# A change to a kernel

A Trainium2 kernel in Tile for eight cores. Each change is traced through the code before it is run; then its result is given, and at the end why.

## The kernel

This version passes the check below. Parts that the changes do not touch are left out, as marked.

~~~python
import math
import numpy as np
import ml_dtypes
import concourse.bass as bass
from concourse import mybir
ACT = mybir.ActivationFunctionType
ALU = mybir.AluOpType
AX = mybir.AxisListType
F32 = mybir.dt.float32
F16 = mybir.dt.float16
BF = mybir.dt.bfloat16
I32 = mybir.dt.int32
LAMBDA_INIT = 0.8 - 0.6 * math.exp(-0.3 * 4)
RMS_EPS = float(np.finfo(np.float32).eps)
# ... lines 15 to 17 left out
def input_shard_spec():
    return {
        "L0_attn_x": (("core_a", "core_b"), None, None),
        "L0_ffn_w_gate": (ALL, None),
        "L0_ffn_w_up": (ALL, None),
        "L0_ffn_w_down": (ALL, None),
        "L1_ffn_w1": (ALL, None, None),
        "L1_ffn_w3": (ALL, None, None),
        "L1_ffn_w2": (ALL, None, None),
    }
def _tables():
    inv_freq = 1.0 / 10000.0 ** (np.arange(0, 8, 2, dtype=np.float32) / 8)
    fr = np.outer(np.arange(1024, dtype=np.float32), inv_freq)
    cos, sin = np.cos(fr), np.sin(fr)
    dyn = np.zeros((2, 128, 12 * 128 + 128 + 64), np.float16)
    p = np.arange(128)
    for h in range(2):
        own = np.where(p < 64, 2 * p + h, 2 * (p - 64) + 1 - h)
        for j in range(4):
            for s in range(3):
                tok = (2 * j + s) * 128 + own if s < 2 else 2 * (128 * j + p) + h
                b = (3 * j + s) * 64
                dyn[h, :, b : b + 64] = np.tile(np.repeat(cos[tok], 4, axis=1), (1, 4))
                dyn[h, :, 768 + b : 832 + b] = np.tile(np.repeat(sin[tok], 4, axis=1), (1, 4))
        dyn[h, own, 1536 + p] = 1.0
        q = 2 * np.arange(64) + h
        dyn[h, :, 1664:1728] = np.where(own[:, None] <= q[None, :], 0.0, -30000.0)
    return dyn
def kernel(tc, ins, outs):
    nc = tc.nc
    V, S, T, P = nc.vector, nc.scalar, nc.tensor, nc.gpsimd
    I = ins
    out = outs[0]
    dyn_d = nc.inline_tensor(_tables(), name="dyn_tab")
    stat = np.zeros((128, 128 + 4 + 128), np.float32)
    stat[:, :128] = np.eye(128)
    pp_ = np.arange(128)
    for i in range(4):
# ... lines 56 to 63 stand in the diff
        wk = es.enter_context(tc.sbuf_pool(name="work", bufs=2))
# ... lines 65 to 71 stand in the diff
        def wt(shape, dt, name, bufs=None):
            return wk.tile(shape, dt, name=name, tag=name, **({"bufs": bufs} if bufs else {}))
# ... lines 74 to 79 stand in the diff
            if op1 is None:
                E.tensor_scalar(out=out, in0=a, scalar1=s1, scalar2=None, op0=op0)
            else:
                E.tensor_scalar(out=out, in0=a, scalar1=s1, scalar2=s2, op0=op0, op1=op1)
        def stt(out, a, s, b, op0, op1, acc=None):
            V.scalar_tensor_tensor(out=out, in0=a, scalar=s, in1=b, op0=op0, op1=op1, accum_out=acc)
        def rsqrt(dst, x, n, iters=2, tag="rs"):
            y = wt([128, n], I32, tag + "y")
            a = wt([128, n], F32, tag + "a")
            ts(V, y[:], x.bitcast(I32), 1, ALU.logical_shift_right)
            ts(V, y[:], y[:], -1.0, ALU.mult, RSQRT_MAGIC, ALU.add)
            yf = y[:].bitcast(F32)
            for it in range(iters):
                tt(V, a[:], yf, yf)
                stt(a[:], a[:], -0.5, x, ALU.mult, ALU.mult)
                stt(dst if it == iters - 1 else yf, a[:], 1.5, yf, ALU.add, ALU.mult)
        x = I["L0_attn_x"]
# ... lines 97 to 155 stand in the diff
                V.bn_stats(out=st[:, k, :], in_=src(k))
            v2 = wt([128, n], F32, tag + "v", 1)
            if n <= 3:
                ag = wt([128, n, 2], F32, tag + "ag", 1)
                for k in range(n):
                    V.bn_aggr(out=ag[:, k, :], in_=st[:, k, :])
                V.tensor_copy(out=mu, in_=ag[:, :, 0])
                ts(V, v2[:], ag[:, :, 1], 1e-5, ALU.add)
            else:
                me, mo = st[:, :, 1], st[:, :, 4]
                d = wt([128, n], F32, tag + "d", 1)
                tt(V, mu, me, mo, ALU.add)
                ts(V, mu, mu, 0.5, ALU.mult)
                tt(V, d[:], me, mo, ALU.subtract)
                tt(V, v2[:], st[:, :, 2], st[:, :, 5], ALU.add)
                tt(V, d[:], d[:], d[:])
                ts(V, v2[:], v2[:], 1.0 / 128, ALU.mult, 1e-5, ALU.add)
                stt(v2[:], d[:], 0.25, v2[:], ALU.mult, ALU.add)
            rsqrt(rstd, v2[:], n, 2, tag + "r")
        xn = ct([128, 8, 128], F16, "xn")
        mu = ct([128, 8], F32, "mu")
        rs = ct([128, 8], F32, "rs")
        def ln_keys(lo, hi):
            layernorm_stats(lambda k: xk[:, lo + k, :], hi - lo, mu[:, lo:hi], rs[:, lo:hi], f"ln{lo}")
            for k in range(lo, hi):
# ... lines 181 to 208 stand in the diff
        vp = ct([128, 8, 8, 17], F16, "vp")
        P.memset(vp[:], 1.0)
        def chunk(j):
            t = pm([128, 2, 128], F16)
# ... lines 213 to 226 stand in the diff
            sq = wt([128, 3, 128], F32, "sq")
            S.copy(qk[:], qk_ps[:])
            S.activation(sq[:], qk_ps[:], ACT.Square)
            S.copy(vp[:, 2 * j : 2 * j + 2, :, 0:16], v_ps[:].rearrange("p k (h e) -> p k h e", e=16))
            yield
            ss = wt([128, 3, 16], F32, "ss")
            V.tensor_reduce(out=ss[:], in_=sq[:].rearrange("p s (g d i) -> p (s g) i d", d=8, i=4), axis=AX.X, op=ALU.add)
            ts(V, ss[:], ss[:], 0.125, ALU.mult, RMS_EPS, ALU.add)
            rih = wt([128, 12, 4], F16, "rih")
            rsqrt(rih[:].rearrange("p a b -> p (a b)"), ss[:].rearrange("p s h -> p (s h)"), 48, 2, "rq")
            yield
            qg = qk[:].rearrange("p s (g d i) -> p (s g) d i", d=8, i=4)
            tt(V, qg, qg, rih[:].unsqueeze(2).to_broadcast([128, 12, 8, 4]))
            cosb = dyn[:, 192 * j : 192 * j + 192].rearrange("p (a c) -> p a c", c=16)
            sinb = dyn[:, 768 + 192 * j : 960 + 192 * j].rearrange("p (a c) -> p a c", c=16)
            qv = qk[:].rearrange("p s (g t c) -> p (s g) t c", t=2, c=16)
            ra = wt([128, 12, 2, 16], F16, "ra")
            rb = wt([128, 12, 2, 16], F16, "rb")
            tt(V, ra[:], qv, cosb.unsqueeze(2).to_broadcast([128, 12, 2, 16]))
            tt(V, rb[:, :, 0, :], qv[:, :, 1, :], sinb)
            tt(V, rb[:, :, 1, :], qv[:, :, 0, :], sinb)
            y = wt([128, 12, 2, 16], F16, "yr")
            tt(V, y[:, :, 0, :], ra[:, :, 0, :], rb[:, :, 0, :], ALU.add)
            tt(V, y[:, :, 1, :], ra[:, :, 1, :], rb[:, :, 1, :], ALU.subtract)
# ... lines 251 to 257 stand in the diff
        def attention(j):
            o = psO.tile([128, 272], F32, name=f"o{j}", tag="o")
            for kb in range(2 * j + 2):
                half = kb == 2 * j + 1
                w = 64 if half else 128
                pt = pts.tile([128, 16, 128], F16, name=f"pt{j}_{kb}", tag="pt")
                for hf in range(2):
                    s = psS.tile([128, 2, 512], F32, name=f"s{j}_{kb}_{hf}", tag="s")
                    for gg in range(2):
                        g = 2 * hf + gg
                        T.matmul(s[:, gg, 0 : 4 * w], lhsT=kT[32 * g : 32 * g + 32, kb, :],
# ... lines 269 to 275 stand in the diff
                for sh in range(16):
                    T.matmul(o[128 - w : 128, 17 * sh : 17 * sh + 17], lhsT=pt[:, sh, 0:w], rhs=vp[:, kb, sh // 2, :],
                             start=kb == 0 and sh == 0, stop=kb == 2 * j + 1 and sh == 15, skip_group_check=True)
                yield
            o3 = o[:].rearrange("p (s e) -> p s e", e=17)
            rl = wt([128, 16], F32, "rl")
            V.reciprocal(rl[:], o3[:, :, 16])
            tt(V, rl[:], rl[:], lamv[:].rearrange("p a b -> p (a b)"))
# ... lines 284 to 307 stand in the diff
        rsq = ct([128, 4], F32, "rsq")
        xnq = ct([128, 4, 128], F32, "xnq")
        xqq = ct([128, 4, 128], F32, "xqq")
        def ffn_in():
            layernorm_stats(lambda k: xq[:, k, :], 4, muq[:], rsq[:], "lq")
            yield
            for j in range(4):
# ... lines 315 to 346 stand in the diff
            yield
        x1 = ct([128, 4, 128], F32, "x1")
        def finish0(j):
            E = V if j == 3 else P
            on = onorm[j]
            od = wt([128, 8, 16], F32, "od")
            ov = on[:].rearrange("p (a b) e -> p a b e", b=2)
            tt(E, od[:], ov[:, :, 0, :], ov[:, :, 1, :], ALU.add)
            sq = wt([128, 8, 16], F32, "osq")
            tt(E, sq[:], od[:], od[:])
            yield
            var = wt([128, 8], F32, "ovar")
            V.tensor_reduce(out=var[:], in_=sq[:], axis=AX.X, op=ALU.add)
            ts(V, var[:], var[:], 1.0 / 16, ALU.mult, 1e-5, ALU.add)
            rv = wt([128, 8], F32, "orv")
            rsqrt(rv[:], var[:], 8, 2, "ro")
            yield
# ... lines 364 to 370 stand in the diff
            sp = pm([128, 128], F32)
            T.matmul(sp[:], lhsT=oT[:], rhs=wprT[:], start=True, stop=True)
            sg = wt([128, 128], F32, "sg")
            stt(sg[:], sp[:], 0.25 * (1.0 - LAMBDA_INIT), g4[:, j, :], ALU.mult, ALU.mult)
            tt(E, x1[:, j, :], sg[:], xq[:, j, :], ALU.add)
            yield
        qnT = ct([128, 4, 128], F16, "qnT")
# ... lines 378 to 386 stand in the diff
            layernorm_stats(lambda k: x1[:, j, :], 1, mu1[:], rs1[:], "l1")
            xn1 = wt([128, 128], F16, "xn1")
# ... lines 389 to 395 stand in the diff
            lg = pm([128, 8], F32)
            T.matmul(lg[:], lhsT=xT, rhs=wgT[:], start=True, stop=True)
            l = wt([128, 8], F32, "lg")
            V.tensor_copy(out=l[:], in_=lg[:])
            m8 = wt([128, 8], F32, "m8")
            V.max(out=m8[:], in_=l[:])
            df = wt([128, 1], F32, "df")
            tt(V, df[:], m8[:, 0:1], m8[:, 1:2], ALU.subtract)
            th = wt([128, 1], F32, "thr")
            S.activation(th[:], df[:], ACT.Tanh, scale=0.5)
            wa = wt([128, 2], F32, "wa")
# ... lines 407 to 418 stand in the diff
            sq = wt([128, 2, 128], F32, "sq1")
            S.activation(sq[:], qkv[:, 0:2, :], ACT.Square)
            S.copy(v1[:, j, :], qkv[:, 2, :])
            ss = wt([128, 2, 16], F32, "ss1")
            V.tensor_reduce(out=ss[:], in_=sq[:].rearrange("p s (h d) -> p s h d", d=8), axis=AX.X, op=ALU.add)
            ts(V, ss[:], ss[:], 1e-24, ALU.max)
            ri = wt([128, 32], F32, "ri1")
            rsqrt(ri[:], ss[:].rearrange("p s h -> p (s h)"), 32, 2, "r1")
            yield
# ... lines 428 to 532 stand in the diff
        def gather(dst, src, pattern):
            with tc.collective(replica_groups=RG, shared_outs=[dst], sems=1) as cc:
                (recv,) = cc.sems
# ... lines 536 to 558 stand in the diff
                    pass
        def mix(main, fillers, per=1):
            f = (s_ for g in fillers for s_ in g)
            for _ in main:
                for _ in range(per):
                    next(f, None)
# ... lines 565 to 596 stand in the diff
        kpair = kev[:, bass.ds(b2, 2), :]
        tt(V, kvs[:], kpair[:, 0, :], kpair[:, 1, :], ALU.add)
        mp = pm([128, 128], F32)
        T.matmul(mp[:], lhsT=kvs[:], rhs=woTs[:], start=True, stop=True)
        M = ct([128, 128], F16, "M")
        V.tensor_copy(out=M[:], in_=mp[:])
        for hh in range(2):
            sp = pm([128, 2, 128], F32)
            for k in range(2):
                T.matmul(sp[:, k, :], lhsT=qnT[:, 2 * hh + k, :], rhs=M[:], start=True, stop=True)
            fo = ct([128, 2, 128], F32, f"fo{hh}")
            tt(V, fo[:], sp[:], gg1[:, 2 * hh : 2 * hh + 2, :])
            ob = ct([128, 2, 128], BF, f"ob{hh}")
# ... lines 610 to 617 stand in the diff
~~~

## The check

Each version is built for the chip and then run in the instruction-level simulator with its race detector on. The run must end, and the outputs must be finite and agree with the reference within bounds. A version can fail by a data race, a semaphore race, a deadlock, NaN or inf, wrong values, a read of memory that it has not written, or a refusal by the build. The simulator fills memory that was never written with NaN and refuses most reads of bytes that still belong to an earlier tile. Tile gives a tile its slot at its first write; tiles of one tag take their slots in the order in which the code first writes them, while other ready work may be reordered; a deadlock over slots is found when the kernel is built.

## Change 1, to the kernel above

~~~diff
--- before.py
+++ after.py
@@ -56,8 +56,8 @@
         stat[:, 128 + i] = (pp_ % 4 == i)
     stat[:, 132:260] = (pp_[:, None] // 8 == pp_[None, :] // 8)
     stat_d = nc.inline_tensor(stat, name="stat_tab")
-    idb_d = nc.inline_tensor(np.eye(128).astype(ml_dtypes.bfloat16), name="idb_tab")
-    idh_d = nc.inline_tensor(np.eye(128).astype(np.float16), name="idh_tab")
+    eyes = np.concatenate([np.eye(128).astype(ml_dtypes.bfloat16).view(np.float16), np.eye(128).astype(np.float16)], axis=1)
+    eyes_d = nc.inline_tensor(eyes, name="eye_tab")
     import contextlib
     with contextlib.ExitStack() as es:
         cp = es.enter_context(tc.sbuf_pool(name="const", bufs=1))
@@ -65,7 +65,8 @@
         pts = es.enter_context(tc.sbuf_pool(name="pts", bufs=3))
         psS = es.enter_context(tc.psum_pool(name="psS", bufs=2))
         psO = es.enter_context(tc.psum_pool(name="psO", bufs=1))
-        psM = es.enter_context(tc.psum_pool(name="psM", bufs=3))
+        psM = es.enter_context(tc.psum_pool(name="psM", bufs=2))
+        psF = es.enter_context(tc.psum_pool(name="psF", bufs=1))
         cnt = [0]
         def ct(shape, dt, name):
             return cp.tile(shape, dt, name=name)
@@ -74,6 +75,9 @@
         def pm(shape, dt):
             cnt[0] += 1
             return psM.tile(shape, dt, name=f"pm{cnt[0]}", tag="pm")
+        def pf(shape, dt):
+            cnt[0] += 1
+            return psF.tile(shape, dt, name=f"pf{cnt[0]}", tag="pf")
         def tt(E, out, a, b, op=ALU.mult):
             E.tensor_tensor(out=out, in0=a, in1=b, op=op)
         def ts(E, out, a, s1, op0, s2=None, op1=None):
@@ -97,59 +101,61 @@
         xk = ct([128, 8, 128], BF, "xk")
         xv = x[0].rearrange("(k p) c -> p k c", p=128)
         nc.sync.dma_start(out=xk[:, 0:2], in_=xv[:, 0:2])
-        nc.sync.dma_start(out=xk[:, 2:8], in_=xv[:, 2:8])
-        idb = ct([128, 128], BF, "idb")
-        nc.scalar.dma_start(out=idb[:], in_=idb_d[:, :])
+        eyes_t = ct([128, 256], F16, "eyes")
+        nc.scalar.dma_start(out=eyes_t[:], in_=eyes_d[:, :])
+        idb = eyes_t[:, 0:128].bitcast(BF)
+        idh = eyes_t[:, 128:256]
         wraw = {}
-        for n in ("Wq", "Wk", "Wv", "Wproj"):
-            t = ct([128, 128], BF, "raw_" + n)
-            nc.scalar.dma_start(out=t[:], in_=I["L0_attn_" + n][:, :])
-            wraw[n] = t
+        def load(E, key, src, shape=(128, 128)):
+            t = ct(list(shape), BF, "raw_" + key)
+            E.dma_start(out=t[:], in_=src)
+            wraw[key] = t
+        for n in ("Wv", "Wk", "Wq"):
+            load(nc.scalar, n, I["L0_attn_" + n][:, :])
+        warm = ct([128, 1], F32, "warm")
+        V.memset(warm[:], 0.0)
+        S.activation(warm[:], warm[:], ACT.Exp)
         hS = nc.sync.snap(nc.sync.partition_id() & 1)
         dyn = ct([128, 1728], F16, "dyn")
         dv = dyn_d[bass.ds(hS, 1)].rearrange("o p f -> (o p) f")
         nc.sync.dma_start(out=dyn[:, 1536:], in_=dv[:, 1536:])
+        nc.sync.dma_start(out=xk[:, 2:8], in_=xv[:, 2:8])
         nc.sync.dma_start(out=dyn[:, :1536], in_=dv[:, :1536])
-        idh = ct([128, 128], F16, "idh")
-        nc.scalar.dma_start(out=idh[:], in_=idh_d[:, :])
         stt_t = ct([128, 260], F32, "stat")
-        nc.scalar.dma_start(out=stt_t[:], in_=stat_d[:, :])
+        nc.sync.dma_start(out=stt_t[:], in_=stat_d[:, :])
         idf = stt_t[:, 0:128]
         mask4 = stt_t[:, 128:132]
         bdm = stt_t[:, 132:260]
         perm = dyn[:, 1536:1664]
         mbias = dyn[:, 1664:1728]
+        fw = ct([128, 176], BF, "fw")
+        P.memset(fw[:], 0.0)
+        nc.sync.dma_start(out=fw[0:44, 0:128], in_=I["L0_ffn_w_gate"][:, :])
+        nc.sync.dma_start(out=fw[44:88, 0:128], in_=I["L0_ffn_w_up"][:, :])
+        nc.sync.dma_start(out=fw[88:120, :], in_=I["L0_ffn_w_down"].rearrange("r (f c) -> (r f) c", f=2))
         xq = ct([128, 4, 128], BF, "xq")
         nc.sync.dma_start(
             out=xq[:],
             in_=x[0].rearrange("(j p two) c -> two p j c", two=2, p=128)[bass.ds(hS, 1)].rearrange("o p j c -> (o p) j c"),
         )
+        load(nc.sync, "Wproj", I["L0_attn_Wproj"][:, :])
         lamb = ct([128, 4, 8], BF, "lamb")
         for i, n in enumerate(("lq1", "lk1", "lq2", "lk2")):
             P.dma_start(out=lamb[:, i, :], in_=I["L0_attn_" + n][:].partition_broadcast(128))
+        m1 = ct([128, 2, 128], BF, "m1")
+        m3 = ct([128, 2, 128], BF, "m3")
+        m2 = ct([128, 256], BF, "m2")
+        nc.sync.dma_start(out=m1[:], in_=I["L1_ffn_w1"][0].rearrange("(c p) h -> p c h", p=128))
+        nc.sync.dma_start(out=m3[:], in_=I["L1_ffn_w3"][0].rearrange("(c p) h -> p c h", p=128))
+        nc.sync.dma_start(out=m2[:], in_=I["L1_ffn_w2"][0])
         for n in ("Wq", "Wk", "Wv", "Wo"):
-            t = ct([128, 128], BF, "raw1_" + n)
-            nc.scalar.dma_start(out=t[:], in_=I["L1_attn_" + n][:, :])
-            wraw["1" + n] = t
-        wgr = ct([8, 128], BF, "wgr")
-        nc.scalar.dma_start(out=wgr[:], in_=I["L1_ffn_wg"][:, :])
+            load(nc.sync, "1" + n, I["L1_attn_" + n][:, :])
+        load(nc.sync, "wg", I["L1_ffn_wg"][:, :], (8, 128))
         ncst = ct([128, 1], BF, "ncst")
         nc.sync.dma_start(
             out=ncst[:],
             in_=I["L1_attn_norm_const"].rearrange("a h b c -> h (a b c)").unsqueeze(1).to_broadcast([16, 8, 1]),
         )
-        m1 = ct([128, 2, 128], BF, "m1")
-        m3 = ct([128, 2, 128], BF, "m3")
-        m2 = ct([128, 256], BF, "m2")
-        P.dma_start(out=m1[:], in_=I["L1_ffn_w1"][0].rearrange("(c p) h -> p c h", p=128))
-        P.dma_start(out=m3[:], in_=I["L1_ffn_w3"][0].rearrange("(c p) h -> p c h", p=128))
-        P.dma_start(out=m2[:], in_=I["L1_ffn_w2"][0])
-        WB = 19
-        fw = ct([128, 304], BF, "fw")
-        P.memset(fw[:], 0.0)
-        P.dma_start(out=fw[0:44, 0:128], in_=I["L0_ffn_w_gate"][:, :])
-        P.dma_start(out=fw[64:108, 0:128], in_=I["L0_ffn_w_up"][:, :])
-        P.dma_start(out=fw[0:32, 128:304], in_=I["L0_ffn_w_down"].rearrange("r (f c) -> (r f) c", f=2))
         def layernorm_stats(src, n, mu, rstd, tag):
             st = wt([128, n, 6], F32, tag + "st", 1)
             for k in range(n):
@@ -181,28 +187,34 @@
                 ts(V, xn[:, k, :], xk[:, k, :], mu[:, k : k + 1], ALU.subtract, rs[:, k : k + 1], ALU.mult)
         ln_keys(0, 2)
         wqkvT = ct([128, 3, 128], F16, "wqkvT")
-        tp = pm([128, 4, 128], BF)
-        for i, n in enumerate(("Wq", "Wk", "Wv", "Wproj")):
-            T.transpose(tp[:, i, :], wraw[n][:], idb[:])
+        tv = pm([128, 128], BF)
+        T.transpose(tv[:], wraw["Wv"][:], idb)
+        tp = pm([128, 2, 128], BF)
+        for i, n in enumerate(("Wq", "Wk")):
+            T.transpose(tp[:, i, :], wraw[n][:], idb)
         for i in range(2):
             S.copy(wqkvT[:, i, :].rearrange("p (g d i) -> p g i d", d=8, i=4), tp[:, i, :].rearrange("p (g i d) -> p g i d", d=8, i=4))
+        wm = wt([128, 8], F32, "wm")
+        V.tensor_reduce(out=wm[:], in_=tv[:].rearrange("p (h e) -> p h e", e=16), axis=AX.X, op=ALU.add)
+        ts(V, wm[:], wm[:], 1.0 / 16, ALU.mult)
+        tt(V, wqkvT[:, 2, :].rearrange("p (h e) -> p h e", e=16), tv[:].rearrange("p (h e) -> p h e", e=16),
+           wm[:].unsqueeze(2).to_broadcast([128, 8, 16]), ALU.subtract)
+        lamv = ct([128, 8, 2], F32, "lamv")
         wprT = ct([128, 128], BF, "wprT")
-        S.copy(wprT[:], tp[:, 3, :])
-        wm = wt([128, 8], F32, "wm")
-        V.tensor_reduce(out=wm[:], in_=tp[:, 2, :].rearrange("p (h e) -> p h e", e=16), axis=AX.X, op=ALU.add)
-        ts(V, wm[:], wm[:], 1.0 / 16, ALU.mult)
-        tt(V, wqkvT[:, 2, :].rearrange("p (h e) -> p h e", e=16), tp[:, 2, :].rearrange("p (h e) -> p h e", e=16),
-           wm[:].unsqueeze(2).to_broadcast([128, 8, 16]), ALU.subtract)
-        lp = wt([128, 2, 8], F32, "lp")
-        tt(V, lp[:], lamb[:].rearrange("p (a b) e -> p a b e", b=2)[:, :, 0, :], lamb[:].rearrange("p (a b) e -> p a b e", b=2)[:, :, 1, :])
-        ls = wt([128, 2], F32, "ls")
-        V.tensor_reduce(out=ls[:], in_=lp[:], axis=AX.X, op=ALU.add)
-        S.activation(ls[:], ls[:], ACT.Exp)
-        lamv = ct([128, 8, 2], F32, "lamv")
-        V.memset(lamv[:], 1.0)
-        tt(V, ls[:, 0:1], ls[:, 1:2], ls[:, 0:1], ALU.subtract)
-        ts(V, ls[:, 0:1], ls[:, 0:1], -LAMBDA_INIT, ALU.add)
-        ts(V, lamv[:, :, 1], lamv[:, :, 1], ls[:, 0:1], ALU.mult)
+        def prep_l0():
+            lp = wt([128, 2, 8], F32, "lp")
+            tt(V, lp[:], lamb[:].rearrange("p (a b) e -> p a b e", b=2)[:, :, 0, :], lamb[:].rearrange("p (a b) e -> p a b e", b=2)[:, :, 1, :])
+            ls = wt([128, 2], F32, "ls")
+            V.tensor_reduce(out=ls[:], in_=lp[:], axis=AX.X, op=ALU.add)
+            S.activation(ls[:], ls[:], ACT.Exp)
+            V.memset(lamv[:], 1.0)
+            tt(V, ls[:, 0:1], ls[:, 1:2], ls[:, 0:1], ALU.subtract)
+            ts(V, ls[:, 0:1], ls[:, 0:1], -LAMBDA_INIT, ALU.add)
+            ts(V, lamv[:, :, 1], lamv[:, :, 1], ls[:, 0:1], ALU.mult)
+            t = pf([128, 128], BF)
+            T.transpose(t[:], wraw["Wproj"][:], idb)
+            S.copy(wprT[:], t[:])
+            yield
         xnT = ct([128, 8, 128], F16, "xnT")
         kT = ct([128, 8, 128], F16, "kT")
         qm = ct([128, 4, 4, 128], F16, "qm")
@@ -213,14 +225,13 @@
             for k in range(2):
                 T.transpose(t[:, k, :], xn[:, 2 * j + k, :], perm)
             S.copy(xnT[:, 2 * j : 2 * j + 2, :], t[:])
-            xqT = wt([128, 2, 64], F16, "xoT")
-            S.copy(xqT[:], t[:, :, 0:64])
             yield
             qk_ps = pm([128, 3, 128], F32)
             v_ps = pm([128, 2, 128], F32)
             for k in range(2):
                 T.matmul(qk_ps[:, k, :], lhsT=xnT[:, 2 * j + k, :], rhs=wqkvT[:, 1, :], start=True, stop=True)
-            T.matmul(qk_ps[:, 2, :], lhsT=xqT[:].rearrange("p a b -> p (a b)"), rhs=wqkvT[:, 0, :], start=True, stop=True)
+            for k in range(2):
+                T.matmul(qk_ps[64 * k : 64 * k + 64, 2, :], lhsT=xnT[:, 2 * j + k, 0:64], rhs=wqkvT[:, 0, :], start=True, stop=True)
             for k in range(2):
                 T.matmul(v_ps[:, k, :], lhsT=xnT[:, 2 * j + k, :], rhs=wqkvT[:, 2, :], start=True, stop=True)
             qk = wt([128, 3, 128], F16, "qk")
@@ -251,7 +262,7 @@
             yield
             t2 = pm([128, 3, 128], F16)
             for s in range(3):
-                T.transpose(t2[:, s, :], y[:, 4 * s : 4 * s + 4].rearrange("p g t c -> p (g t c)"), idh[:])
+                T.transpose(t2[:, s, :], y[:, 4 * s : 4 * s + 4].rearrange("p g t c -> p (g t c)"), idh)
             V.tensor_copy(out=kT[:, 2 * j : 2 * j + 2, :], in_=t2[:, 0:2, :])
             tt(V, qm[:, j], t2[:, 2, :].unsqueeze(1).to_broadcast([128, 4, 128]), mask4.unsqueeze(2).to_broadcast([128, 4, 128]))
         onorm = {}
@@ -269,7 +280,7 @@
                                  rhs=qm[32 * g : 32 * g + 32, j, :, 128 - w : 128], start=True, stop=kb < 2 * j)
                     if kb >= 2 * j:
                         for gg in range(2):
-                            T.matmul(s[:, gg, 0 : 4 * w].rearrange("p (i c) -> p i c", i=4)[:, :, 0:64], lhsT=idh[:],
+                            T.matmul(s[:, gg, 0 : 4 * w].rearrange("p (i c) -> p i c", i=4)[:, :, 0:64], lhsT=idh,
                                      rhs=mbias.unsqueeze(1).to_broadcast([128, 4, 64]), start=False, stop=True)
                     S.activation(pt[:, 8 * hf : 8 * hf + 8, 0:w].rearrange("p (g i) c -> p g i c", g=2),
                                  s[:, :, 0 : 4 * w].rearrange("p g (i c) -> p g i c", i=4), ACT.Exp, scale=1.0 / math.sqrt(8.0))
@@ -284,24 +295,29 @@
             on = wt([128, 16, 16], F32, "on")
             tt(V, on[:], o3[:, :, 0:16], rl[:].unsqueeze(2).to_broadcast([128, 16, 16]))
             onorm[j] = on
-        def quant(xin, n, dst, floor, tag):
+        def quant(xin, n, dst, floor, tag, shrink=None, E=None):
             nb = n // 16
             mx = wt([128, nb], F32, tag + "mx")
             V.tensor_reduce(out=mx[:], in_=xin.rearrange("p (b e) -> p b e", e=16), axis=AX.X, op=ALU.max, apply_absolute_value=True)
             ts(V, mx[:], mx[:], 1.0 / 6.0, ALU.mult, floor, ALU.max)
+            E = E or P
             rc = wt([128, nb], F32, tag + "rc")
-            V.reciprocal(rc[:], mx[:])
+            if shrink:
+                ts(V, rc[:], mx[:], shrink, ALU.mult)
+                V.reciprocal(rc[:], rc[:])
+            else:
+                V.reciprocal(rc[:], mx[:])
             v = wt([128, n], F32, tag + "v")
             c = wt([128, n], F32, tag + "c")
             b3 = lambda a: a.rearrange("p (b e) -> p b e", e=16)
             bc = lambda a: a.unsqueeze(2).to_broadcast([128, nb, 16])
-            tt(P, b3(v[:]), b3(xin), bc(rc[:]))
+            tt(E, b3(v[:]), b3(xin), bc(rc[:]))
             yield
             ts(V, c[:].bitcast(I32), v[:].bitcast(I32), 0x7F800000, ALU.bitwise_and)
             ts(V, c[:], c[:], 1.0, ALU.max, GRID_MAGIC, ALU.mult)
-            tt(P, v[:], v[:], c[:], ALU.add)
-            tt(P, v[:], v[:], c[:], ALU.subtract)
-            tt(P, b3(dst), b3(v[:]), bc(mx[:]))
+            tt(E, v[:], v[:], c[:], ALU.add)
+            tt(E, v[:], v[:], c[:], ALU.subtract)
+            tt(E, b3(dst), b3(v[:]), bc(mx[:]))
             yield
         g4 = ct([128, 4, 128], F32, "g4")
         muq = ct([128, 4], F32, "muq")
@@ -315,32 +331,36 @@
                 ts(P, xnq[:, j, :], xq[:, j, :], muq[:, j : j + 1], ALU.subtract, rsq[:, j : j + 1], ALU.mult)
             yield from quant(xnq[:].rearrange("p j c -> p (j c)"), 512, xqq[:].rearrange("p j c -> p (j c)"), 1e-12, "qx")
         def ffn(j):
-            tx = pm([128, 128], F32)
+            tx = pf([128, 128], F32)
             T.transpose(tx[:], xqq[:, j, :], idf)
             xqT = wt([128, 128], F32, "xqT")
             S.copy(xqT[:], tx[:])
             yield
-            gp = pm([128, 352], F32)
-            up = pm([128, 352], F32)
-            T.matmul(gp[:], lhsT=xqT[:], rhs=fev[:, :, 0:44], start=True, stop=True)
-            T.matmul(up[:], lhsT=xqT[:], rhs=fev[:, :, 44:88], start=True, stop=True)
             th = wt([128, 352], F32, "th")
-            S.activation(th[:], gp[:], ACT.Tanh, scale=0.5)
-            stt(th[:], th[:], 1.0, gp[:], ALU.add, ALU.mult)
-            tt(V, th[:], th[:], up[:])
-            yield
+            for a in range(2):
+                gu = pf([128, 2, 176], F32)
+                for w in range(2):
+                    T.matmul(gu[:, w, :], lhsT=xqT[:], rhs=fev[:, 4 * a : 4 * a + 4, 44 * w : 44 * w + 44], start=True, stop=True)
+                ta = th[:, 176 * a : 176 * a + 176]
+                S.activation(ta, gu[:, 0, :], ACT.Tanh, scale=0.5)
+                stt(ta, ta, 1.0, gu[:, 0, :], ALU.add, ALU.mult)
+                tt(V, ta, ta, gu[:, 1, :])
+                yield
             hq = wt([128, 352], F32, "hq")
             yield from quant(th[:], 352, hq[:], 2e-12, "qh")
-            ht = pm([128, 4, 128], F32)
-            for q in range(4):
-                T.transpose(ht[0:88, q, :], hq[:, 88 * q : 88 * q + 88], idf)
+            ht = pf([128, 4, 128], F32)
+            parts = [(n, c0, f) for f in range(2) for n, c0 in ((128, 0), (48, 128))]
+            for q, (n, c0, f) in enumerate(parts):
+                T.transpose(ht[0:n, q, :], hq[:, 176 * f + c0 : 176 * f + c0 + n], idf)
             hT = wt([128, 4, 128], F32, "hT")
-            S.copy(hT[0:88], ht[0:88])
-            yield
-            yp = pm([128, 128], F32)
-            for q in range(4):
-                rhs = fev[0:88, :, 88 + 32 * (q % 2) : 120 + 32 * (q % 2)].rearrange("p r (w f) -> p r w f", f=2)[:, :, :, q // 2]
-                T.matmul(yp[:], lhsT=hT[0:88, q, :], rhs=rhs, start=q == 0, stop=q == 3)
+            for n, k in ((128, 0), (48, 1)):
+                S.copy(hT[0:n].rearrange("p (f k) c -> p f k c", k=2)[:, :, k], ht[0:n].rearrange("p (f k) c -> p f k c", k=2)[:, :, k])
+            yield
+            yp = pf([128, 128], F32)
+            for q, (n, c0, f) in enumerate(parts):
+                o0 = 88 if c0 == 0 else 120
+                rhs = fev[0:n, :, o0 : o0 + 32].rearrange("p r (w f) -> p r w f", f=2)[:, :, :, f]
+                T.matmul(yp[:], lhsT=hT[0:n, q, :], rhs=rhs, start=q == 0, stop=q == 3)
             ty = wt([128, 128], F32, "ty")
             S.activation(ty[:], yp[:], ACT.Tanh, scale=0.25)
             stt(g4[:, j, :], ty[:], 1.0, yp[:], ALU.add, ALU.mult)
@@ -364,7 +384,7 @@
             oh = wt([128, 8, 16], F16, "oh")
             tt(E, oh[:], od[:], rv[:].unsqueeze(2).to_broadcast([128, 8, 16]))
             tp = pm([128, 128], F16)
-            T.transpose(tp[:], oh[:].rearrange("p a e -> p (a e)"), idh[:])
+            T.transpose(tp[:], oh[:].rearrange("p a e -> p (a e)"), idh)
             oT = wt([128, 128], F16, "oT")
             S.copy(oT[:], tp[:])
             yield
@@ -378,9 +398,10 @@
         kn = ct([128, 4, 2, 128], F16, "kn")
         v1 = ct([128, 4, 128], F16, "v1")
         xT1 = ct([128, 512], F16, "xT1")
-        xw = ct([128, 8, 512], F16, "xw")
-        wdr = nc.dram_tensor("wdr", [512, 8], F16)
-        wbc = ct([128, 4, 128, 8], F16, "wbc")
+        xw = ct([128, 8, 384], F16, "xw")
+        wdr = nc.dram_tensor("wdr", [384, 8], F16)
+        wbc = ct([128, 3, 128, 8], F16, "wbc")
+        ews = {}
         def layer1(j):
             mu1 = wt([128, 1], F32, "mu1")
             rs1 = wt([128, 1], F32, "rs1")
@@ -389,7 +410,7 @@
             ts(V if j == 3 else P, xn1[:], x1[:, j, :], mu1[:], ALU.subtract, rs1[:], ALU.mult)
             yield
             tp = pm([128, 128], F16)
-            T.transpose(tp[:], xn1[:], idh[:])
+            T.transpose(tp[:], xn1[:], idh)
             xT = xT1[:, 128 * j : 128 * j + 128]
             S.copy(xT, tp[:])
             yield
@@ -407,12 +428,14 @@
             ts(V, wa[:, 0:1], th[:], 0.5, ALU.mult, 0.5, ALU.add)
             ts(V, wa[:, 1:2], th[:], -0.5, ALU.mult, 0.5, ALU.add)
             e1 = wt([128, 8], F32, "e1")
-            ew = wt([128, 8], F16, "ew")
+            ew = wt([128, 8], F32 if j == 3 else F16, f"ew{j == 3}")
+            ews[j] = ew
             ts(V, e1[:], l[:], m8[:, 0:1], ALU.is_equal, wa[:, 0:1], ALU.mult)
             ts(V, l[:], l[:], m8[:, 1:2], ALU.is_equal, wa[:, 1:2], ALU.mult)
             tt(V, ew[:], e1[:], l[:], ALU.add)
-            nc.sync.dma_start(out=wdr[128 * j : 128 * j + 128, :], in_=ew[:])
-            nc.sync.dma_start(out=wbc[:, j], in_=wdr[128 * j : 128 * j + 128, :].partition_broadcast(128))
+            if j < 3:
+                nc.sync.dma_start(out=wdr[128 * j : 128 * j + 128, :], in_=ew[:])
+                nc.sync.dma_start(out=wbc[:, j], in_=wdr[128 * j : 128 * j + 128, :].partition_broadcast(128))
             yield
             qkv = pm([128, 3, 128], F32)
             T.matmul(qkv[:], lhsT=xT, rhs=w1T[:, 0:384].rearrange("p (a b) -> p a b", a=3), start=True, stop=True)
@@ -428,105 +451,73 @@
             tt(V, kn[:, j].rearrange("p s (h d) -> p (s h) d", d=8), qkv[:, 0:2, :].rearrange("p s (h d) -> p (s h) d", d=8),
                ri[:].unsqueeze(2).to_broadcast([128, 32, 8]))
             tq = pm([128, 128], F16)
-            T.transpose(tq[:], kn[:, j, 0, :], idh[:])
+            T.transpose(tq[:], kn[:, j, 0, :], idh)
             S.copy(qnT[:, j, :], tq[:])
             yield
-            tt(P, xw[:, :, 128 * j : 128 * j + 128], xT.unsqueeze(1).to_broadcast([128, 8, 128]), wbc[:, j].rearrange("p t e -> p e t"))
-            yield
-        def moe(lo, hi, y):
-            n = 128 * (hi - lo)
-            c0 = 128 * lo
+            if j < 3:
+                tt(P, xw[:, :, 128 * j : 128 * j + 128], xT.unsqueeze(1).to_broadcast([128, 8, 128]), wbc[:, j].rearrange("p t e -> p e t"))
+            yield
+        def moe3(y):
+            n = 384
             for e in range(8):
                 for cc in range(2):
-                    h1 = pm([128, n], F32)
-                    h3 = pm([128, n], F32)
-                    T.matmul(h1[:], lhsT=mev[:, e, 128 * cc : 128 * cc + 128], rhs=xT1[:, c0 : c0 + n], start=True, stop=True)
-                    T.matmul(h3[:], lhsT=mev[:, e, 256 + 128 * cc : 384 + 128 * cc], rhs=xw[:, e, c0 : c0 + n], start=True, stop=True)
-                    sl = wt([128, n], BF, f"sl{n}")
-                    S.activation(sl[:], h1[:], ACT.Silu)
-                    a = wt([128, n], BF, f"a{n}")
-                    tt(V, a[:], sl[:], h3[:])
-                    for k in range(hi - lo):
-                        first = e == 0 and cc == 0 and k == 0
-                        last = e == 7 and cc == 1 and k == hi - lo - 1
+                    h = psS.tile([128, 2, 512], F32, name=f"h{e}_{cc}", tag="s")
+                    T.matmul(h[:, 0, 0:n], lhsT=mev[:, e, 128 * cc : 128 * cc + 128], rhs=xT1[:, 0:n], start=True, stop=True)
+                    T.matmul(h[:, 1, 0:n], lhsT=mev[:, e, 256 + 128 * cc : 384 + 128 * cc], rhs=xw[:, e, 0:n], start=True, stop=True)
+                    sl = wt([128, n], BF, "sl", 3)
+                    S.activation(sl[:], h[:, 0, 0:n], ACT.Silu)
+                    a = wt([128, n], BF, "a", 3)
+                    tt(V, a[:], sl[:], h[:, 1, 0:n])
+                    for k in range(3):
                         T.matmul(y[:, 128 * k : 128 * k + 128], lhsT=a[:, 128 * k : 128 * k + 128],
-                                 rhs=mev[:, e, 512 + 128 * cc : 640 + 128 * cc], start=first, stop=last, skip_group_check=True)
+                                 rhs=mev[:, e, 512 + 128 * cc : 640 + 128 * cc],
+                                 start=e == 0 and cc == 0 and k == 0, stop=e == 7 and cc == 1 and k == 2, skip_group_check=True)
                     yield
+        def moe1(ew, acc):
+            for ep in range(4):
+                h = psS.tile([128, 2, 512], F32, name=f"h3_{ep}", tag="s")
+                y = pf([128, 2, 128], F32) if ep % 2 else psO.tile([128, 2, 128], F32, name=f"y3_{ep}", tag="o")
+                for q in range(4):
+                    e, cc = 2 * ep + q // 2, q % 2
+                    T.matmul(h[:, 0, 128 * q : 128 * q + 128], lhsT=mev[:, e, 128 * cc : 128 * cc + 128], rhs=xT1[:, 384:512], start=True, stop=True)
+                    T.matmul(h[:, 1, 128 * q : 128 * q + 128], lhsT=mev[:, e, 256 + 128 * cc : 384 + 128 * cc], rhs=xT1[:, 384:512], start=True, stop=True)
+                sl = wt([128, 512], BF, "sl3")
+                S.activation(sl[:], h[:, 0, :], ACT.Silu)
+                a = wt([128, 512], BF, "a3")
+                tt(V, a[:], sl[:], h[:, 1, :])
+                for q in range(4):
+                    e, cc = 2 * ep + q // 2, q % 2
+                    T.matmul(y[:, q // 2, :], lhsT=a[:, 128 * q : 128 * q + 128], rhs=mev[:, e, 512 + 128 * cc : 640 + 128 * cc],
+                             start=cc == 0, stop=cc == 1)
+                for k in range(2):
+                    e = 2 * ep + k
+                    if e == 0:
+                        ts(V, acc, y[:, k, :], ew[:, e : e + 1], ALU.mult)
+                    else:
+                        stt(acc, y[:, k, :], ew[:, e : e + 1], acc, ALU.mult, ALU.add)
+                yield
+        fmine = ct([128, 152], F32, "fmine")
+        mmine = ct([128, 768], BF, "mmine")
         def prep_ffn_weights():
-            nb = WB
-            b3 = lambda a: a.rearrange("p (b e) -> p b e", e=16)
-            bc = lambda a: a.unsqueeze(2).to_broadcast([128, nb, 16])
-            w = ct([128, 304], F32, "fwf")
-            P.tensor_copy(out=w[:], in_=fw[:])
-            wa = ct([128, 304], F32, "fwa")
-            ts(V, wa[:].bitcast(I32), w[:].bitcast(I32), 0x7FFFFFFF, ALU.bitwise_and)
-            mx = ct([128, nb], F32, "fmx")
-            V.tensor_reduce(out=mx[:], in_=b3(wa[:]), axis=AX.X, op=ALU.max)
-            s = ct([128, nb], F32, "fs")
-            d = ct([128, nb], F32, "fd")
-            ts(P, s[:], mx[:], 1.0 / 6.0, ALU.mult)
-            ts(P, d[:], s[:], 4.0, ALU.mult)
-            tt(P, d[:], mx[:], d[:], ALU.subtract)
-            s2 = ct([128, nb], F32, "fs2")
-            ts(P, s2[:], s[:], 2.0, ALU.mult)
-            tt(P, d[:], d[:], s2[:], ALU.subtract)
-            ts(P, d[:], d[:], 1.0 / 6.0, ALU.mult)
-            tt(P, s[:], s[:], d[:], ALU.add)
-            ts(P, s[:], s[:], 1e-12, ALU.max)
-            rc = ct([128, nb], F32, "frc")
-            V.reciprocal(rc[:], s[:])
-            sh = ct([128, nb], F32, "fsh")
-            sl = ct([128, nb], F32, "fsl")
-            ts(V, sh[:].bitcast(I32), s[:].bitcast(I32), 0xFFFFF000 - 2**32, ALU.bitwise_and)
-            tt(P, sl[:], s[:], sh[:], ALU.subtract)
-            q = ct([128, 304], F32, "fq")
-            qh = ct([128, 304], F32, "fqh")
-            ql = ct([128, 304], F32, "fql")
-            r = ct([128, 304], F32, "fr")
-            t = ct([128, 304], F32, "ft")
-            tt(P, b3(q[:]), b3(wa[:]), bc(rc[:]))
-            ts(V, qh[:].bitcast(I32), q[:].bitcast(I32), 0xFFFFF000 - 2**32, ALU.bitwise_and)
-            tt(P, ql[:], q[:], qh[:], ALU.subtract)
-            tt(P, b3(t[:]), b3(qh[:]), bc(sh[:]))
-            tt(P, r[:], wa[:], t[:], ALU.subtract)
-            for a_, b_ in ((qh, sl), (ql, sh), (ql, sl)):
-                tt(P, b3(t[:]), b3(a_[:]), bc(b_[:]))
-                tt(P, r[:], r[:], t[:], ALU.subtract)
-            tt(P, b3(r[:]), b3(r[:]), bc(rc[:]))
-            tt(P, q[:], q[:], r[:], ALU.add)
-            ts(V, r[:], q[:], 0.25, ALU.is_gt)
-            for m in (0.75, 1.25, 1.75):
-                stt(r[:], q[:], m, r[:], ALU.is_gt, ALU.add)
-            ts(V, t[:], q[:], 5.0, ALU.is_gt, 2.0, ALU.mult)
-            for m in (2.5, 3.5):
-                stt(t[:], q[:], m, t[:], ALU.is_gt, ALU.add)
-            stt(r[:], t[:], 2.0, r[:], ALU.mult, ALU.add)
-            ts(V, t[:].bitcast(I32), w[:].bitcast(I32), -(2**31), ALU.bitwise_and)
-            ts(P, r[:], r[:], 0.5, ALU.mult)
-            tt(P, b3(r[:]), b3(r[:]), bc(s[:]))
-            wq = ct([128, 304], F32, "fwq")
-            tt(V, wq[:].bitcast(I32), r[:].bitcast(I32), t[:].bitcast(I32), ALU.bitwise_or)
-            mine = ct([128, 152], F32, "fmine")
-            P.memset(mine[:], 0.0)
-            tp = pm([128, 108 + 64], F32)
-            T.transpose(tp[:, 0:108], wq[0:108, 0:128], idf[0:108, 0:108])
-            for q2 in range(2):
-                T.transpose(tp[0:88, 108 + 32 * q2 : 140 + 32 * q2], wq[0:32, 128 + 88 * q2 : 216 + 88 * q2], idf[0:32, 0:32])
-            V.tensor_copy(out=mine[:, 0:44], in_=tp[:, 0:44])
-            V.tensor_copy(out=mine[:, 44:88], in_=tp[:, 64:108])
-            V.tensor_copy(out=mine[0:88, 88:152], in_=tp[0:88, 108:172])
-            return mine
+            wq = ct([128, 176], F32, "fwq")
+            yield from quant(fw[:], 176, wq[:], 1e-12, "qw", shrink=1.0 + 2.0**-16, E=V)
+            tp = pf([128, 2, 128], F32)
+            P.memset(fmine[:], 0.0)
+            T.transpose(tp[:, 0, 0:120], wq[0:120, 0:128], idf[0:120, 0:120])
+            T.transpose(tp[0:48, 1, 0:120], wq[0:120, 128:176], idf[0:120, 0:120])
+            V.tensor_copy(out=fmine[:, 0:120], in_=tp[:, 0, 0:120])
+            V.tensor_copy(out=fmine[0:48, 120:152], in_=tp[0:48, 1, 88:120])
+            gather(fev[:], fmine[:], "R p f -> S p R f")
+            yield
         def prep_moe_weights():
-            mine = ct([128, 768], BF, "mmine")
+            src = [m1[:, 0, :], m1[:, 1, :], m3[:, 0, :], m3[:, 1, :], m2[:, 0:128], m2[:, 128:256]]
             for blk in range(2):
-                t = pm([128, 3, 128], BF)
+                t = pf([128, 3, 128], BF)
                 for i in range(3):
-                    n = 3 * blk + i
-                    src = (m1[:, n, :], m3[:, n - 2, :], m2[:, 128 * (n - 4) : 128 * (n - 4) + 128])[n // 2] if False else (
-                        m1[:, n, :] if n < 2 else m3[:, n - 2, :] if n < 4 else m2[:, 128 * (n - 4) : 128 * (n - 3)])
-                    T.transpose(t[:, i, :], src, idb[:])
-                S.copy(mine[:, 384 * blk : 384 * blk + 384].rearrange("p (a b) -> p a b", a=3), t[:])
-            return mine
+                    T.transpose(t[:, i, :], src[3 * blk + i], idb)
+                S.copy(mmine[:, 384 * blk : 384 * blk + 384].rearrange("p (a b) -> p a b", a=3), t[:])
+            gather(mev[:], mmine[:], "R p f -> S p R f")
+            yield
         RG = [list(range(8))]
         fev = ct([128, 8, 152], F32, "fev")
         mev = ct([128, 8, 768], BF, "mev")
@@ -536,23 +527,23 @@
                 n = cc.remote_dma_broadcast_einops(dst, src, remote_sem=recv, repeat=pattern)
                 cc.wait_inc(recv, 16, acquire=[dst])
         w1T = ct([128, 384], BF, "w1T")
-        woT = ct([128, 128], BF, "woT")
+        woTs = ct([128, 128], F16, "woTs")
         wgT = ct([128, 8], BF, "wgT")
         vsc = ct([128, 1], F32, "vsc")
         def prep_l1():
-            t = pm([128, 4, 128], BF)
+            t = pf([128, 4, 128], BF)
             for i, n in enumerate(("1Wq", "1Wk", "1Wv", "1Wo")):
-                T.transpose(t[:, i, :], wraw[n][:], idb[:])
+                T.transpose(t[:, i, :], wraw[n][:], idb)
             S.copy(w1T[:].rearrange("p (a b) -> p a b", a=3), t[:, 0:3, :])
-            t2 = pm([128, 8], BF)
-            T.transpose(t2[:], wgr[:], idb[0:8, 0:8])
-            S.copy(wgT[:], t2[:])
             S.activation(vsc[:], ncst[:], ACT.Tanh, scale=0.5)
             ts(V, vsc[:], vsc[:], 1.0, ALU.add, -0.5 * math.log(1024.0), ALU.mult)
             S.activation(vsc[:], vsc[:], ACT.Exp)
-            woTs = ct([128, 128], F16, "woTs")
             ts(V, woTs[:], t[:, 3, :], vsc[:], ALU.mult)
-            return woTs
+            yield
+            t2 = pf([128, 8], BF)
+            T.transpose(t2[:], wraw["wg"][:], idb[0:8, 0:8])
+            S.copy(wgT[:], t2[:])
+            yield
         def run(*gens):
             for g in gens:
                 for _ in g:
@@ -565,32 +556,29 @@
             for _ in f:
                 pass
         run(chunk(0))
-        ln_keys(2, 8)
-        fm = prep_ffn_weights()
-        gather(fev[:], fm[:], "R p f -> S p R f")
-        mm_ = prep_moe_weights()
-        gather(mev[:], mm_[:], "R p f -> S p R f")
-        mix(attention(0), [chunk(1)], 2)
-        woTs = prep_l1()
-        mix(attention(1), [chunk(2), ffn_in()], 2)
-        mix(attention(2), [chunk(3), ffn(0), ffn(1), finish0(0)], 3)
-        mix(attention(3), [finish0(1), layer1(0), ffn(2), layer1(1), finish0(2), ffn(3), layer1(2)], 5)
-        ya = psS.tile([128, 384], F32, name="ya", tag="s")
-        yb = psS.tile([128, 128], F32, name="yb", tag="s")
+        ln_keys(2, 4)
+        mix(attention(0), [prep_l0(), chunk(1), prep_ffn_weights()], 3)
+        ln_keys(4, 8)
+        mix(attention(1), [chunk(2), ffn_in(), prep_moe_weights(), prep_l1()], 3)
+        mix(attention(2), [chunk(3), ffn(0), finish0(0), ffn(1), layer1(0)], 4)
+        mix(attention(3), [finish0(1), layer1(1), ffn(2), finish0(2), layer1(2), ffn(3)], 4)
+        kvm = ct([128, 128], F16, "kvm")
+        kev = ct([128, 8, 128], F16, "kev")
         def last():
             yield from finish0(3)
             yield from layer1(3)
-        mix(last(), [moe(0, 3, ya)], 1)
-        kvp = pm([128, 128], F32)
-        for j in range(4):
-            T.matmul(kvp[:], lhsT=v1[:, j, :], rhs=kn[:, j, 1, :], start=j == 0, stop=j == 3)
-        kvm = ct([128, 128], F16, "kvm")
-        tt(V, kvm[:], kvp[:], bdm)
-        kev = ct([128, 8, 128], F16, "kev")
-        gather(kev[:], kvm[:], "R p f -> S p R f")
-        run(moe(3, 4, yb))
+            kvp = pm([128, 128], F32)
+            for j in range(4):
+                T.matmul(kvp[:], lhsT=v1[:, j, :], rhs=kn[:, j, 1, :], start=j == 0, stop=j == 3)
+            tt(V, kvm[:], kvp[:], bdm)
+            gather(kev[:], kvm[:], "R p f -> S p R f")
+            yield
+        ya = psO.tile([128, 384], F32, name="ya", tag="o")
+        yb = ct([128, 128], F32, "yb")
+        mix(last(), [moe3(ya)], 1)
         gg1 = ct([128, 4, 128], F32, "gg1")
         S.activation(gg1[:, 0:3, :], ya[:].rearrange("p (k c) -> p k c", k=3), ACT.Silu)
+        run(moe1(ews[3], yb[:]))
         S.activation(gg1[:, 3, :], yb[:], ACT.Silu)
         b2 = V.snap(V.partition_id() & 6)
         kvs = ct([128, 128], F16, "kvs")
@@ -610,8 +598,7 @@
             tt(V, ob[:], fo[:], x1[:, 2 * hh : 2 * hh + 2, :], ALU.add)
             oe = ct([128, 2, 8, 128], BF, f"oe{hh}")
             gather(oe[:], ob[:], "R p j c -> S p j R c")
-            for b in range(4):
-                for k in range(2):
-                    (nc.sync if (b + k) % 2 else nc.scalar).dma_start(
-                        out=out[b].rearrange("(j p h) c -> p j (h c)", p=128, h=2)[:, 2 * hh + k],
-                        in_=oe[:, k, 2 * b : 2 * b + 2, :].rearrange("p h c -> p (h c)"))
+            for k in range(2):
+                (nc.sync if k else nc.scalar).dma_start(
+                    out=out.rearrange("b (j p h) c -> p j b (h c)", p=128, h=2)[:, 2 * hh + k],
+                    in_=oe[:, k].rearrange("p (b h) c -> p b (h c)", h=2))
~~~

### Trace

1. Hunks in order.
 - One `eyes` table replaces `idb_d`/`idh_d`.
 - `psM` goes from 3 to 2 buffers, and `psF` with 1 buffer and a `pf` helper arrive.
 - Loads move queue; `fw` shrinks to [128,176] with rows 0:44, 44:88, 88:120; `warm` is added.
 - `tv`/`tp` split; `prep_l0` becomes a generator.
 - `chunk` loses `xqT` and writes `qk_ps` in two partition halves.
 - `quant` gains `shrink` and `E`; `ffn` is rewritten onto `pf`.
 - `layer1` keeps `ews`, and `wdr`/`wbc`/`xw` cover three blocks.
 - `moe` splits into `moe3` and `moe1`.
 - `prep_ffn_weights` uses `quant`, and the gathers move inside the generators.
 - The driver order changes, and so does the output DMA.

2. PSUM space. `psS` tiles are [128,2,512] F32, two banks each, times 2 buffers: 4. `psO` 1, `psM` 2, `psF` 1. The total is 8, the bank count. The largest `pf` tiles are `gu` at 2·176·4 = 1408 B and `ht` at 2048 B; both fit one bank. SBUF shrinks: the 304-wide F32 temporaries go, and `xw` and `wbc` each lose 2 KiB. The new `sl`, `a`, `sl3`, `a3`, `yb` are smaller than that.

3. Identity. Two [128,128] two-byte arrays are joined along axis 1 into [128,256]. `idb = eyes_t[:, 0:128].bitcast(BF)` recovers the bf16 bits, and `idh` is the fp16 half. Widths match, and bf16 1.0 read as fp16 is a finite pattern.

4. Loads. Do the moves from `P` to `nc.sync` hide a cast? The Trainium skill says a cast in a DMA needs the GpSimd queue. In the old code `L1_ffn_wg` and the attention weights already reached BF tiles through `nc.scalar`. The old exact quantiser also worked from a BF `fw`, which would not match a float32 weight. The evidence points to bf16 inputs, though no printed line declares the FFN dtypes. `fw` is memset whole before the three DMAs, and w_down's 16 x 352 viewed as `(r f) c` is 32 rows of 176, filling 88:120.

5. Do two `psM` slots suffice? Setup holds `tv` and `tp`; both are read before `chunk(0)` writes `t`. In `chunk`, `t` is drained by the `xnT` copy, then `qk_ps` and `v_ps` take the two slots. Both are read before `t2`. In `layer1`, `qkv` stays live up to `kn`, and `tq` comes after. `mix` chains fillers one after another, and `attention` uses no `pm`, so no other generator interposes a tile. Two is enough.

6. One `psF` slot. In `ffn`: `tx` is read by `S.copy`; `gu` trip a=0 is read by Tanh, `stt`, `tt` before a=1; then `ht`, then `yp`. `prep_l1` reads `t[:, 3, :]` into `woTs` before `t2` is written. `prep_moe_weights` copies block 0 out before block 1. In no printed generator is a second `pf` tile written while reads of the first remain to be issued.

7. `qk_ps[64 * k : 64 * k + 64, 2, :]`: for k=1, M=64, K=128, output start partition 64, a legal column tile; `attention` already writes `o[64:128]` so. Its `start=True` clears bits only in quadrants 2 and 3, and nothing pending accumulates in that bank. Row 64k+i is token `xnT[:, 2j+k, i]`, the same order as the removed flattened `xqT`.

8. Weight quantisation. The old thresholds used `is_gt`, so ties went down (5 to 4, 0.75 to 0.5). Does the magic-number rounding break them? `shrink=1.0 + 2.0**-16` makes q = 5 become about 4.9999, rounding to 4; 0.75 becomes 0.74999, to 0.5; 3.5 goes to 3. The maximum 6 becomes 5.9999 and still rounds to 6. A non-tie is a ratio of 8-bit mantissas against t/6; the nearest gap is around 1/1536, far above 2^-16, so none crosses. The scale `mx` is unshrunk in the final multiply. Blank blocks give 0·(about 1e12) = 0, finite.

9. Layout of `fmine`. The first transpose puts gate in 0:44, up in 44:88, down for c 0..127 in 88:120; the second fills [0:48] of 120:152 with c 128..175. In `ffn`, parts run (128,0,f0), (48,128,f0), (128,0,f1), (48,128,f1), with q = 2f+k. `o0` is 88 or 120, and `[:, :, :, f]` selects the matching half of 176. `hT[0:48]` is read only where copied. `gu` for a=0 covers ranks 0..3, for a=1 ranks 4..7: columns 0:176 and 176:352 of `th`. All agree.

10. Order of first reads. `lamv`: attention(0) yields at kb=0, and the first filler step runs all of `prep_l0`; the read of `lamv` follows the kb loop. chunk(1) needs keys 2,3 from `ln_keys(2, 4)`; chunks 2 and 3 follow `ln_keys(4, 8)`. `fev` is gathered in the first mix and read in the third; `w1T`, `wgT` come from the second. `mix` drains its leftovers with `for _ in f`.

11. `on` has two slots and `onorm[j]` lives long. `on` of j=2 needs `onorm[0]` free. attention(2) gives 6·4 = 24 filler steps: chunk(3) takes 4, ffn(0) takes 7, so finish0(0) reads `onorm[0]` at step 12, before the new write. In attention(3) finish0(1) is first. No slot cycle.

12. MoE. In `moe3` only the first matmul into `ya` has `start`; columns for k=1,2 find cleared bits and overwrite, as the skill's PSUM rules say. `moe1`: `y[:, 0, :]` finishes before the `start` for `y[:, 1, :]` clears bits. Slot `o`: `ya` is read by Silu into `gg1[:, 0:3, :]` before `y3_0` is written. `ew` for j=3 is F32 under its own tag `ewTrue`, so nothing rotates over it. `ts` writes `acc` at e=0 before `stt` reads it, with one PSUM input each. Routing after W2 is linear, so equal to scaling h3.

13. Gathers keep the order fev, mev, kev, oe0, oe1 on every core, with const-pool destinations written once. `kev` is allocated before `last()`. The internals of `gather` are partly left out.

14. Output: index [:, 2hh+k] gives [128,4,256] with (h c) contiguous; `oe[:, k]` regrouped with R = 2b+h has the same shape and order.

15. Forecast: no printed line yields a fault. The riskiest new piece is the re-laid FFN weight path, closed by `o0 = 88 if c0 == 0 else 120` matching the two `fmine` copies and by the shrink's margin. The residual doubt is the FFN weight dtype on the sync queue and the unprinted gather body. A pass is expected.

Verdict before the run: it passes the check (chance of passing: 86 in 100).

### Result

The version passed the check.

## Why change 1 passed

A near version read memory that it had not written, or went out of bounds:

~~~text
concourse.bass_interp.WorkerFailure: Worker process crashed during simulation: 1 (exit code 1), 2 (exit code 1), 3 (exit code 1), 4 (exit code 1), 5 (exit code 1), 6 (exit code 1), 7 (exit code 1), 8 (exit code 1)
Worker 1 raised RuntimeError: Attempt to read data for sbuf tensor lamv_204 (id: 37) accessed memory that's uninitialized
(The other workers' errors are in this exception's `raised`, and on stderr.)
~~~

From that version to this one:

~~~diff
--- before.py
+++ after.py
@@ -558,7 +558,7 @@
         run(chunk(0))
         ln_keys(2, 4)
-        mix(attention(0), [chunk(1), prep_ffn_weights()], 2)
+        mix(attention(0), [prep_l0(), chunk(1), prep_ffn_weights()], 3)
         ln_keys(4, 8)
-        mix(attention(1), [chunk(2), ffn_in(), prep_moe_weights(), prep_l0(), prep_l1()], 3)
+        mix(attention(1), [chunk(2), ffn_in(), prep_moe_weights(), prep_l1()], 3)
         mix(attention(2), [chunk(3), ffn(0), finish0(0), ffn(1), layer1(0)], 4)
         mix(attention(3), [finish0(1), layer1(1), ffn(2), finish0(2), layer1(2), ffn(3)], 4)
~~~

The place most easily broken is `lamv`, whose writer moved into the generator `prep_l0`. Tile takes dependencies from the order in which the code issues instructions, so that generator must be stepped before the first read. The first read is `tt(V, rl[:], rl[:], lamv[:]...)`, after the `kb` loop of `attention(0)`.

`mix` steps its fillers at each yield of the main generator. `attention(0)` yields twice. At the first yield, `next(f, None)` enters `prep_l0()`, first in `[prep_l0(), chunk(1), prep_ffn_weights()]`. Its only `yield` stands at its end, so the `lamv` memset and scaling are all issued there.

The near version lists `prep_l0()` in the fillers of `attention(1)`. `attention(0)` therefore reads `lamv` with no write issued, which is the message's "sbuf tensor lamv_204 ... accessed memory that's uninitialized". The message names the tensor but not the instruction; of the printed reads of `lamv`, only that one is issued before any write. The old kernel wrote `lamv` in straight-line setup before any `attention`. The deciding rule follows from the code's issue order and the stated check that unwritten memory may as a rule not be read.

The other risks close as well: `psM` and `psF` are each drained before reuse, and the `fmine` columns match the `o0` slices.

On a chip. No chip run of this version is shown, and a pass in the simulator leaves that open.

The trace in hindsight. Step 10 decided it: "the first filler step runs all of `prep_l0`; the read of `lamv` follows the kb loop" is exactly what the near version lacks.

Step 13 is false in "The internals of `gather` are partly left out", and step 15 in "the unprinted gather body". `remote_dma_broadcast_einops` and `cc.wait_inc(recv, 16, acquire=[dst])` stand as context in the diff, so later reads of `dst` wait for 16.

Step 4 guessed the FFN weight dtype; the accepted build settles the doubt about a cast on the sync queue. Step 8 used `GRID_MAGIC`, whose value is left out; the value check supports the rounding for these inputs. The other counts hold, among them 8 PSUM banks, 24 filler steps and the read at step 12.

To carry over. When straight-line setup is turned into a generator fed to `mix`, find the first read of each tile it writes and check that the generator is stepped past that write before the reading line is issued.
